# A change to a kernel

A Trainium2 kernel in Tile. Each change is traced through the code before it is run; then its result is given, and at the end why.

## The inputs

From the reference program:

~~~python
kernel_name = 'mk_prb_d1_jaxref_r4_b26716'
_drawn_inputs = setup_inputs
def setup_inputs(seed: int=0):
    np.random.seed(seed)
    _w = jnp.asarray
    def _L0_attn_setup():
        import jax, jax.numpy as jnp
        import numpy as np
        import math
        D_MODEL = 512
        NUM_HEADS = 16
        HEAD_DIM = D_MODEL // NUM_HEADS
        key = jax.random.key(seed)
        k_x, k_wqkv, k_bqkv, k_wo, k_bo = jax.random.split(key, 5)
        B, S = (2, 512)
        scale = 1.0 / math.sqrt(D_MODEL)
        return {'x': jax.random.normal(k_x, (B, S, D_MODEL), dtype=jnp.float32), 'w_qkv': jax.random.normal(k_wqkv, (3 * D_MODEL, D_MODEL), dtype=jnp.float32) * scale, 'b_qkv': jax.random.normal(k_bqkv, (3 * D_MODEL,), dtype=jnp.float32) * 0.01, 'w_out': jax.random.normal(k_wo, (D_MODEL, D_MODEL), dtype=jnp.float32) * scale, 'b_out': jax.random.normal(k_bo, (D_MODEL,), dtype=jnp.float32) * 0.01}
    _L0_attn_in = _L0_attn_setup()
    def _L0_ffn_setup():
        import jax, jax.numpy as jnp
        import numpy as np
        HIDDEN = 512
        INTER = 1408
        B, S = (2, 512)
        def _ternary(key, shape):
            return jax.random.randint(key, shape, -1, 2).astype(jnp.float32)
        key = jax.random.key(seed)
        ks = jax.random.split(key, 7)
        x = jax.random.normal(ks[0], (B, S, HIDDEN), dtype=jnp.float32)
        gate_w = _ternary(ks[1], (INTER, HIDDEN))
        up_w = _ternary(ks[2], (INTER, HIDDEN))
        down_w = _ternary(ks[3], (HIDDEN, INTER))
        gate_s = jax.random.uniform(ks[4], (INTER,), minval=0.01, maxval=0.1, dtype=jnp.float32)
        up_s = jax.random.uniform(ks[5], (INTER,), minval=0.01, maxval=0.1, dtype=jnp.float32)
        down_s = jax.random.uniform(ks[6], (HIDDEN,), minval=0.01, maxval=0.1, dtype=jnp.float32)
        return {'x': x, 'gate_w': gate_w, 'up_w': up_w, 'down_w': down_w, 'gate_s': gate_s, 'up_s': up_s, 'down_s': down_s}
    _L0_ffn_in = _L0_ffn_setup()
    _d = {'L0_attn_x': _L0_attn_in['x'], 'L0_attn_w_qkv': _L0_attn_in['w_qkv'], 'L0_attn_b_qkv': _L0_attn_in['b_qkv'], 'L0_attn_w_out': _L0_attn_in['w_out'], 'L0_attn_b_out': _L0_attn_in['b_out'], 'L0_ffn_gate_w': _L0_ffn_in['gate_w'], 'L0_ffn_up_w': _L0_ffn_in['up_w'], 'L0_ffn_down_w': _L0_ffn_in['down_w'], 'L0_ffn_gate_s': _L0_ffn_in['gate_s'], 'L0_ffn_up_s': _L0_ffn_in['up_s'], 'L0_ffn_down_s': _L0_ffn_in['down_s']}
    _x0 = _d['L0_attn_x']
    _d['L0_attn_x'] = jax.random.normal(jax.random.fold_in(jax.random.key(seed), 1), (16, 512, 512), dtype=_x0.dtype)
    del _x0
    return _d
def setup_inputs(seed=0):
    import zlib
    import numpy as np
    out = dict(_drawn_inputs(seed))
    spreads = {}
    factors = {'L0_attn_b_qkv': 8.0, 'L0_attn_b_out': 8.0}
    for name, (base, spread) in spreads.items():
        noise = np.random.default_rng([zlib.crc32(name.encode()), seed]).standard_normal(out[name].shape)
        drawn = base * np.exp(spread * noise) if base else spread * noise
        out[name] = jnp.asarray(drawn.astype(out[name].dtype))
    for name, factor in factors.items():
        out[name] = (out[name] * factor).astype(out[name].dtype)
    return out
~~~

## The kernel

This version passes the check below.

~~~python
import math
from contextlib import ExitStack
import concourse.bass as bass
import concourse.tile as tile
from concourse import mybir
from concourse.masks import make_identity
from concourse._compat import with_exitstack
F16 = mybir.dt.float16
F32 = mybir.dt.float32
I32 = mybir.dt.int32
AF = mybir.ActivationFunctionType
ALU = mybir.AluOpType
AX = mybir.AxisListType
PSUM = bass.MemoryType.PSUM
NB, S, D = 16, 512, 512
H, HD = 16, 32
I = 1408
P = 128
KC = D // P
IC = I // P
NT = S // P
NG = H // 4
EPS = 1e-5
KROW = 99
def newton_rsqrt(nc, y, v, t):
    yi = y.bitcast(I32)
    nc.vector.tensor_scalar(yi, v.bitcast(I32), 1, None, ALU.logical_shift_right)
    nc.vector.tensor_scalar(yi, yi, -1, 0x5F3759DF, ALU.mult, ALU.add)
    for _ in range(3):
        nc.vector.scalar_tensor_tensor(t, v, -0.5, y, ALU.mult, ALU.mult)
        nc.vector.tensor_tensor(t, t, y, ALU.mult)
        nc.vector.scalar_tensor_tensor(y, t, 1.5, y, ALU.add, ALU.mult)
@with_exitstack
def fast_path(ctx, tc, good, x, wqkvT, bqk, bv, woT, bo, wgT, wuT, wdT, gs, us, dsc, out):
    nc = tc.nc
    pool = lambda name, **kw: ctx.enter_context(tc.tile_pool(name=name, bufs=1, **kw))
    cp = pool("const")
    wk = pool("work")
    pp = pool("psum", space=PSUM)
    def tmp32(name, tag="tmp32", bufs=4):
        return wk.tile([P, 512], F32, tag=tag, name=name, bufs=bufs)
    def tmp16(name):
        return wk.tile([P, 512], F16, tag="tmp16", name=name, bufs=4)
    def mm(name, dt=F32):
        return pp.tile([P, 512], dt, tag="mm", name=name, bufs=3)
    ident = cp.tile([P, P], F32, name="ident")
    make_identity(nc, ident)
    ident16 = cp.tile([P, P], F16, name="ident16")
    nc.vector.tensor_copy(ident16, ident)
    sel = cp.tile([32, 4, P], F16, name="sel")
    sel16 = cp.tile([32, 16], F32, name="sel16")
    nc.vector.tensor_tensor(sel16, ident[0:32, 0:16], ident[0:32, 16:32], ALU.add)
    nc.vector.tensor_copy(
        sel.rearrange("p i (j d) -> p (i j) d", j=4), sel16.unsqueeze(2).to_broadcast([32, 16, 32])
    )
    mask = cp.tile([P, 512], mybir.dt.bfloat16, name="mask")
    nc.gpsimd.memset(mask, 0.0)
    nc.gpsimd.affine_select(
        mask[:, 384:512], mask[:, 384:512], [[-1, P]], ALU.is_ge, -1e30, base=0, channel_multiplier=1
    )
    bqk_c = cp.tile([P, 8], F32, name="bqk_c")
    nc.sync.dma_start(bqk_c, bqk)
    nc.vector.tensor_scalar(bqk_c[:, 0:4], bqk_c[:, 0:4], 16.0 / math.sqrt(HD), None, ALU.mult)
    nc.vector.tensor_scalar(bqk_c[:, 4:8], bqk_c[:, 4:8], 8.0, None, ALU.mult)
    bv_b = cp.tile([P, 512], F32, name="bv_b")
    nc.sync.dma_start(bv_b, bv.partition_broadcast(P))
    nc.vector.tensor_scalar(bv_b, bv_b, 32.0, None, ALU.mult)
    bo_b = cp.tile([P, 512], F32, name="bo_b")
    nc.sync.dma_start(bo_b, bo.partition_broadcast(P))
    ds_b = cp.tile([P, 512], F32, name="ds_b")
    nc.sync.dma_start(ds_b, dsc.partition_broadcast(P))
    flags = cp.tile([P, 48], F32, name="flags")
    vmin = cp.tile([P, NT], F32, name="vmin")
    nc.gpsimd.memset(vmin, 3e38)
    gsus = tmp32("gsus")
    gs_c, us_c = gsus[:, 0:IC], gsus[:, IC : 2 * IC]
    nc.sync.dma_start(gs_c, gs)
    nc.sync.dma_start(us_c, us)
    def absmax(col, src, axis=AX.X):
        nc.vector.tensor_reduce(flags[:, col : col + 1], src, axis, ALU.max, apply_absolute_value=True)
    absmax(42, bqk_c[:, 0:4])
    absmax(43, bqk_c[:, 4:8])
    absmax(44, bv_b)
    absmax(45, gs_c)
    absmax(46, us_c)
    gt_c = cp.tile([P, IC], F32, name="gt_c")
    nc.vector.tensor_scalar(gt_c, gs_c, 2.0 ** -11, None, ALU.mult)
    gu_c = cp.tile([P, IC], F32, name="gu_c")
    nc.vector.scalar_tensor_tensor(gu_c, gs_c, 2.0 ** -17, us_c, ALU.mult, ALU.mult)
    NS = 2
    QSt = [cp.tile([P, 4, 512], F16, name=f"QS{n}") for n in range(NS)]
    KSt = [cp.tile([P, 4, 512], F16, name=f"KS{n}") for n in range(NS)]
    for n in range(NS):
        nc.gpsimd.memset(KSt[n][96:99], 2.0 ** -9)
        nc.gpsimd.memset(KSt[n][96:98], 4.0)
        nc.gpsimd.memset(KSt[n][96:97], 8192.0)
    wq_h = cp.tile([P, KC, 3 * D], F16, name="wq_h")
    wq_l = cp.tile([P, KC, 3 * D], F16, name="wq_l")
    wo_h = cp.tile([P, KC, D], F16, name="wo_h")
    wo_l = cp.tile([P, KC, D], F16, name="wo_l")
    wg = cp.tile([P, KC, I], F16, name="wg")
    wu = cp.tile([P, KC, I], F16, name="wu")
    wd = cp.tile([P, IC, D], F16, name="wd")
    def load_split(src, h, l, name):
        n = src.shape[1]
        t = tmp32(name)
        nc.sync.dma_start(t[:, :n], src)
        nc.scalar.mul(h, t[:, :n], 256.0)
        nc.vector.scalar_tensor_tensor(l, t[:, :n], 256.0, h, ALU.mult, ALU.subtract)
    def load_exact(src, h, col, name):
        n = src.shape[1]
        t = tmp32(name)
        nc.sync.dma_start(t[:, :n], src)
        nc.scalar.copy(h, t[:, :n])
        nc.vector.scalar_tensor_tensor(
            t[:, :n], t[:, :n], 1.0, h, ALU.mult, ALU.not_equal, accum_out=flags[:, col : col + 1]
        )
    def load_wqkv(part):
        for kc in range(KC):
            load_split(
                wqkvT[kc * P : (kc + 1) * P, part * 512 : part * 512 + 512],
                wq_h[:, kc, part * 512 : part * 512 + 512],
                wq_l[:, kc, part * 512 : part * 512 + 512],
                f"wst_{part}_{kc}",
            )
    def load_wo():
        for kc in range(KC):
            load_split(woT[kc * P : (kc + 1) * P, :], wo_h[:, kc, :], wo_l[:, kc, :], f"wo_{kc}")
    def load_gu(c0):
        c1 = min(c0 + 512, I)
        for kc in range(KC):
            load_exact(wgT[kc * P : (kc + 1) * P, c0:c1], wg[:, kc, c0:c1], 3 * kc + c0 // 512, f"wg_{kc}_{c0}")
            load_exact(wuT[kc * P : (kc + 1) * P, c0:c1], wu[:, kc, c0:c1], 12 + 3 * kc + c0 // 512, f"wu_{kc}_{c0}")
    def load_wd():
        for ic in range(IC):
            load_exact(wdT[ic * P : (ic + 1) * P, :], wd[:, ic, :], 24 + ic, f"wd_{ic}")
    events = []
    def at(when, fn, *a):
        events.append((when, len(events), fn, a))
    class Fill:
        def __init__(self):
            self.items, self.total = [], 0.0
        def pe(self, dur, fn, *a):
            self.items.append((dur, fn, a))
            self.total += dur
        def after(self, lag, fn, *a):
            self.items.append((None, fn, a, lag))
        def place(self, t0, length):
            t, k = t0, length / max(self.total, 1e-9)
            for it in self.items:
                if it[0] is None:
                    at(t + it[3], it[1], *it[2])
                else:
                    at(t, it[1], *it[2])
                    t += it[0] * k
    def mm_group(f, ps, ops, piece=4):
        n = len(ops)
        def run(k0, k1):
            for k in range(k0, k1):
                l, r = ops[k]()
                nc.tensor.matmul(ps(), l, r, start=(k == 0), stop=(k == n - 1))
        for k0 in range(0, n, piece):
            k1 = min(k0 + piece, n)
            f.pe(0.2135 * (k1 - k0), run, k0, k1)
    class Lazy:
        def __init__(self, make):
            self.make, self.t = make, None
        def __call__(self):
            if self.t is None:
                self.t = self.make()
            return self.t
    st = [dict() for _ in range(NB)]
    grp = {}
    def ln_load(b):
        s = st[b]
        s["xs"] = []
        for tb in range(NT):
            xc = wk.tile([P, 512], F32, tag="xc", name=f"xc_{b}_{tb}", bufs=4)
            nc.sync.dma_start(xc, x[b, tb * P : (tb + 1) * P, :])
            s["xs"].append(xc)
        s["mv"] = wk.tile([P, NT, 2], F32, tag="mv", name=f"mv_{b}", bufs=2)
        s["bs"] = wk.tile([P, NT, 6], F32, tag="bs", name=f"bs_{b}", bufs=1)
    def ln_stat(b, tb):
        s = st[b]
        nc.vector.bn_stats(s["bs"][:, tb, :], s["xs"][tb])
        nc.vector.bn_aggr(s["mv"][:, tb, :], s["bs"][:, tb, :])
    def ln_rstd(b):
        s = st[b]
        v, y, t = (wk.tile([P, NT], F32, tag="ln_" + n, name=f"ln_{n}_{b}", bufs=1) for n in "vyt")
        nc.vector.tensor_scalar(v, s["mv"][:, :, 1], EPS, 2.0 ** -20, ALU.add, ALU.mult)
        nc.vector.tensor_tensor(vmin, vmin, s["mv"][:, :, 1], ALU.min)
        newton_rsqrt(nc, y, v, t)
        s["rstd"] = y
    def ln_norm(b, tb):
        s = st[b]
        xc = s["xs"][tb]
        nc.vector.tensor_scalar(
            xc, xc, s["mv"][:, tb, 0:1], s["rstd"][:, tb : tb + 1], ALU.subtract, ALU.mult
        )
    def ln_tr(f, b, kc):
        s = st[b]
        ps = Lazy(lambda: mm(f"lnT_{b}_{kc}"))
        def tr():
            if kc == 0:
                s["xh"] = wk.tile([P, KC, 512], F16, tag="xh", name=f"xh_{b}", bufs=2)
                s["xl"] = wk.tile([P, KC, 512], F16, tag="xl", name=f"xl_{b}", bufs=2)
            for tb in range(NT):
                nc.tensor.transpose(
                    ps()[:, tb * P : (tb + 1) * P], s["xs"][tb][:, kc * P : (kc + 1) * P], ident
                )
        f.pe(0.45, tr)
        f.after(0.3, lambda: nc.scalar.copy(s["xh"][:, kc, :], ps()))
        f.after(1.0, lambda: nc.vector.tensor_tensor(s["xl"][:, kc, :], ps(), s["xh"][:, kc, :], ALU.subtract))
    def qk_proj(f, b, g, which):
        s = st[b]
        off = which * 512 + g * P
        nm = f"{b}_{g}_{which}"
        ps = Lazy(lambda: mm("qk_" + nm))
        t = Lazy(lambda: tmp32("qkt_" + nm))
        h = Lazy(lambda: tmp16("qkh_" + nm))
        l = Lazy(lambda: tmp16("qkl_" + nm))
        mm_group(
            f,
            ps,
            [
                (lambda w=w, xx=xx, kc=kc: (w[:, kc, off : off + P], s[xx][:, kc, :]))
                for w, xx in ((wq_h, "xh"), (wq_h, "xl"), (wq_l, "xh"))
                for kc in range(KC)
            ],
        )
        sc = 2.0 ** -14 / math.sqrt(HD) if which == 0 else 2.0 ** -15
        bias = bqk_c[:, 4 * which + g : 4 * which + g + 1]
        f.after(0.3, lambda: nc.scalar.activation(t(), ps(), AF.Identity, bias=bias, scale=sc))
        f.after(1.2, lambda: nc.vector.tensor_copy(h(), t()))
        f.after(1.8, lambda: nc.gpsimd.tensor_tensor(l(), t(), h(), ALU.subtract))
        s[("qk", g, which)] = (h, l)
    def qk_place(b, g):
        slot = (b * NG + g) % NS
        for which in (0, 1):
            h, l = st[b].pop(("qk", g, which))
            dst = (QSt if which == 0 else KSt)[slot]
            order = (h, h, l) if which == 0 else (h, l, h)
            for r, src in enumerate(order):
                nc.sync.dma_start(dst[32 * r : 32 * r + 32], src())
    def v_proj(f, b, tb):
        s = st[b]
        ps = Lazy(lambda: mm(f"v_{b}_{tb}"))
        t = Lazy(lambda: tmp32(f"vt_{b}_{tb}"))
        if tb == 0:
            s["vh"] = Lazy(lambda: wk.tile([P, NT, 512], F16, tag="vh", name=f"vh_{b}", bufs=2))
            s["vl"] = Lazy(lambda: wk.tile([P, NT, 512], F16, tag="vl", name=f"vl_{b}", bufs=2))
        mm_group(
            f,
            ps,
            [
                (lambda w=w, xx=xx, kc=kc: (s[xx][:, kc, tb * P : (tb + 1) * P], w[:, kc, 1024:1536]))
                for xx, w in (("xh", wq_h), ("xh", wq_l), ("xl", wq_h))
                for kc in range(KC)
            ],
        )
        def cast():
            nc.vector.scalar_tensor_tensor(t(), ps(), 2.0 ** -13, bv_b, ALU.mult, ALU.add)
            nc.vector.tensor_copy(s["vh"]()[:, tb, :], t())
        f.after(0.3, cast)
        f.after(
            1.5, lambda: nc.gpsimd.tensor_tensor(s["vl"]()[:, tb, :], t(), s["vh"]()[:, tb, :], ALU.subtract)
        )
    def s1_step(when, b, g, j, i):
        slot = (b * NG + g) % NS
        c = j * 4 + i
        n = (i + 1) * P
        ps = Lazy(lambda: pp.tile([P, 512], F32, tag="s1", name=f"s1_{b}_{g}_{j}_{i}", bufs=2))
        d = grp[(b, g)]
        def score():
            nc.tensor.matmul(
                ps()[:, :n],
                QSt[slot][0:96, j, i * P : (i + 1) * P],
                KSt[slot][0:96, j, 0:n],
                start=True,
                stop=True,
            )
        def rowmax():
            nc.vector.tensor_tensor_reduce(
                ps()[:, :n], ps()[:, :n], mask[:, 512 - n :], -(2.0 ** -7), 3e38, ALU.add, ALU.min,
                d["negm"]()[:, c : c + 1],
            )
        def rowsum():
            nc.scalar.activation(
                ps()[:, :n], ps()[:, :n], AF.Exp, bias=d["negm"]()[:, c : c + 1], scale=-1.0,
                accum_out=d["den"]()[:, c : c + 1],
            )
        at(when, score)
        at(when + 0.35, rowmax)
        at(when + 0.55 + 0.15 + 0.001 * n, rowsum)
    def s1_fin(when, b, g):
        slot = (b * NG + g) % NS
        d = grp[(b, g)]
        nm = f"{b}_{g}"
        pc = Lazy(lambda: wk.tile([P, 80], F16, tag="pc", name="pc_" + nm, bufs=1))
        ps = Lazy(lambda: pp.tile([P, 512], F16, tag="s2", name="mT_" + nm, bufs=2))
        mT = Lazy(lambda: wk.tile([80, P], F16, tag="mT", name="mTs_" + nm, bufs=2))
        def pieces():
            p, negm, den = pc(), d["negm"](), d["den"]()
            r1 = wk.tile([P, 16], F32, tag="r1", name="r1_" + nm, bufs=1)
            r2 = wk.tile([P, 16], F32, tag="r2", name="r2_" + nm, bufs=1)
            rd = wk.tile([P, 16], F32, tag="rd", name="rd_" + nm, bufs=1)
            nc.vector.tensor_scalar(p[:, 32:48], negm, 2.0 ** -6, None, ALU.mult)
            nc.vector.scalar_tensor_tensor(r1, p[:, 32:48], -64.0, negm, ALU.mult, ALU.add)
            nc.vector.tensor_scalar(p[:, 48:64], r1, 32.0, None, ALU.mult)
            nc.vector.scalar_tensor_tensor(r2, p[:, 48:64], -(2.0 ** -5), r1, ALU.mult, ALU.add)
            nc.vector.tensor_scalar(p[:, 64:80], r2, 2.0 ** 16, None, ALU.mult)
            nc.vector.reciprocal(
                rd.rearrange("p (i j) -> p j i", i=4), den.rearrange("p (j i) -> p j i", i=4)
            )
            nc.vector.tensor_scalar(p[:, 0:16], rd, 512.0, None, ALU.mult)
            nc.vector.scalar_tensor_tensor(p[:, 16:32], rd, 512.0, p[:, 0:16], ALU.mult, ALU.subtract)
        def place():
            nc.vector.tensor_copy(mT(), ps()[:80, :P])
            nc.sync.dma_start(QSt[slot][96:99].rearrange("p j (i c) -> p (j i) c", i=4), mT()[32:80])
            d["rT"] = mT()[0:32]
        at(when, pieces)
        at(when + 1.2, lambda: nc.tensor.transpose(ps()[:80, :P], pc(), ident16))
        at(when + 1.5, place)
    def s2_step(when, b, g, kb, js):
        d = grp[(b, g)]
        slot = (b * NG + g) % NS
        nm = f"{b}_{g}_{kb}_{js[0]}"
        n = S - kb * P
        w = n * len(js)
        ps = Lazy(lambda: pp.tile([P, 512], F32, tag="s2", name="s2_" + nm, bufs=2))
        p32 = Lazy(lambda: tmp32("p_" + nm, "p32", 3))
        ph = Lazy(lambda: wk.tile([P, 512], F16, tag="ph", name="ph_" + nm, bufs=7))
        pl = Lazy(lambda: wk.tile([P, 512], F16, tag="pl", name="pl_" + nm, bufs=7))
        def score():
            for u, j in enumerate(js):
                nc.tensor.matmul(
                    ps()[:, u * n : (u + 1) * n],
                    KSt[slot][0:KROW, j, kb * P : (kb + 1) * P],
                    QSt[slot][0:KROW, j, kb * P : 512],
                    start=True,
                    stop=True,
                )
        def causal():
            dg = p32()[:, :w].rearrange("p (u n) -> p u n", n=n)[:, :, 0:P]
            nc.gpsimd.affine_select(
                dg, dg, [[0, len(js)], [1, P]], ALU.is_ge, 0.0, base=0, channel_multiplier=-1
            )
        at(when, score)
        at(when + 0.35, lambda: nc.scalar.activation(p32()[:, :w], ps()[:, :w], AF.Exp, scale=2.0 ** -7))
        at(when + 0.95, causal)
        at(when + 1.5, lambda: nc.scalar.mul(ph()[:, :w], p32()[:, :w], 2.0 ** 15))
        at(
            when + 2.1,
            lambda: nc.vector.scalar_tensor_tensor(
                pl()[:, :w], p32()[:, :w], 2.0 ** 15, ph()[:, :w], ALU.mult, ALU.subtract
            ),
        )
        for u, j in enumerate(js):
            d[("p", kb, j)] = tuple(
                (lambda z=z, u=u: z()[:, u * n : (u + 1) * n]) for z in (ph, pl)
            )
    def av_step(when, b, g, kb):
        d = grp[(b, g)]
        def run(ps_i, vn, pi):
            for j in range(4):
                f = g * P + j * 32
                nc.tensor.matmul(
                    d["av"]()[j * 32 : (j + 1) * 32, kb * P : 512],
                    st[b][vn]()[:, kb, f : f + 32],
                    d[("p", kb, j)][pi](),
                    start=(kb == 0 and ps_i == 0),
                    stop=(kb == 3 and ps_i == 2),
                    skip_group_check=True,
                )
        for ps_i, (vn, pi) in enumerate((("vh", 0), ("vl", 0), ("vh", 1))):
            at(when + 0.3 * ps_i, run, ps_i, vn, pi)
    def av_fin(when, b, g):
        d = grp[(b, g)]
        nm = f"{b}_{g}"
        R = Lazy(lambda: pp.tile([P, 512], F32, tag="s2", name="R_" + nm, bufs=2))
        r = Lazy(lambda: tmp32("Rs_" + nm, "r32", 1))
        oh = Lazy(lambda: wk.tile([P, 512], F16, tag="oh", name="oh_" + nm, bufs=5))
        ol = Lazy(lambda: wk.tile([P, 512], F16, tag="ol", name="ol_" + nm, bufs=5))
        def spread():
            for i in range(4):
                nc.tensor.matmul(R()[:, i * P : (i + 1) * P], sel[:, i, :], d["rT"], start=True, stop=True)
        at(when - 1.3, spread)
        at(when - 0.9, lambda: nc.scalar.copy(r(), R()))
        at(
            when + 0.3,
            lambda: nc.vector.scalar_tensor_tensor(r(), d["av"](), 2.0 ** -24, r(), ALU.mult, ALU.mult),
        )
        at(when + 1.2, lambda: nc.scalar.copy(oh(), r()))
        at(when + 1.9, lambda: nc.gpsimd.tensor_tensor(ol(), r(), oh(), ALU.subtract))
        st[b][("o", g)] = (oh, ol)
    def ffn_chunk(f, b, ic):
        s = st[b]
        nm = f"{b}_{ic}"
        pg = Lazy(lambda: mm("g_" + nm))
        pu = Lazy(lambda: mm("u_" + nm))
        t = Lazy(lambda: tmp32("ft_" + nm))
        hh = Lazy(lambda: wk.tile([P, 512], F16, tag="hh", name="hh_" + nm, bufs=11))
        hl = Lazy(lambda: wk.tile([P, 512], F16, tag="hl", name="hl_" + nm, bufs=11))
        s[("hd", ic)] = (hh, hl)
        ops = lambda w: [
            (lambda xx=xx, kc=kc: (w[:, kc, ic * P : (ic + 1) * P], s[xx][:, kc, :]))
            for kc in range(KC)
            for xx in ("xh", "xl")
        ]
        mm_group(f, pg, ops(wg))
        f.after(0.3, lambda: nc.scalar.activation(t(), pg(), AF.Tanh, scale=gt_c[:, ic : ic + 1]))
        f.after(1.1, lambda: nc.vector.scalar_tensor_tensor(t(), t(), 1.0, pg(), ALU.add, ALU.mult))
        mm_group(f, pu, ops(wu))
        f.after(
            0.3,
            lambda: nc.vector.scalar_tensor_tensor(t(), pu(), gu_c[:, ic : ic + 1], t(), ALU.mult, ALU.mult),
        )
        f.after(1.2, lambda: nc.scalar.copy(hh(), t()))
        f.after(2.0, lambda: nc.gpsimd.tensor_tensor(hl(), t(), hh(), ALU.subtract))
    def down_tile(f, b, tb):
        s = st[b]
        ps = Lazy(lambda: mm(f"dn_{b}_{tb}"))
        xr = Lazy(lambda: wk.tile([P, 512], F32, tag="xr", name=f"xr_{b}_{tb}", bufs=1))
        y = Lazy(lambda: wk.tile([P, 512], F32, tag="y", name=f"y_{b}_{tb}", bufs=4))
        s[("y", tb)] = y
        f.after(0.0, lambda: nc.sync.dma_start(xr(), x[b, tb * P : (tb + 1) * P, :]))
        f.after(2.5, lambda: nc.gpsimd.tensor_tensor(xr(), xr(), bo_b, ALU.add))
        mm_group(
            f,
            ps,
            [
                (lambda ic=ic, u=u: (s[("hd", ic)][u]()[:, tb * P : (tb + 1) * P], wd[:, ic, :]))
                for ic in range(IC)
                for u in range(2)
            ],
        )
        f.after(
            0.3, lambda: nc.vector.scalar_tensor_tensor(y(), ps(), 2.0 ** -4, ds_b, ALU.mult, ALU.mult)
        )
        f.after(1.1, lambda: nc.gpsimd.tensor_tensor(y(), y(), xr(), ALU.add))
    def out_tile(f, b, tb):
        s = st[b]
        ps = Lazy(lambda: mm(f"op_{b}_{tb}"))
        mm_group(
            f,
            ps,
            [
                (lambda g=g, u=u, w=w: (s[("o", g)][u]()[:, tb * P : (tb + 1) * P], w[:, g, :]))
                for g in range(NG)
                for u, w in ((0, wo_h), (0, wo_l), (1, wo_h))
            ],
        )
        f.after(
            0.3,
            lambda: nc.vector.scalar_tensor_tensor(
                s[("y", tb)](), ps(), 2.0 ** -13, s[("y", tb)](), ALU.mult, ALU.add
            ),
        )
        f.after(1.2, lambda: nc.sync.dma_start(out[b, tb * P : (tb + 1) * P, :], s[("y", tb)]()))
    ranges = cp.tile([P, 44], F32, name="ranges")
    rng_src = [(wq_h, kc, 512 * k) for k in range(3) for kc in range(KC)]
    rng_src += [(wo_h, kc, 0) for kc in range(KC)]
    rng_cols = {38: (0, 4), 39: (4, 8), 40: (8, 12), 41: (12, 16)}
    for col, w in ((35, wg), (36, wu), (37, wd)):
        k0 = len(rng_src)
        if w is wd:
            rng_src += [(w, ic, 0) for ic in range(IC)]
        else:
            rng_src += [(w, kc, c0) for kc in range(KC) for c0 in (0, 704)]
        rng_cols[col] = (k0, len(rng_src))
    def weight_range(k):
        w, a, c0 = rng_src[k]
        n = 704 if (w is wg or w is wu) else 512
        nc.vector.tensor_reduce(
            ranges[:, k : k + 1], w[:, a, c0 : c0 + n], AX.X, ALU.max, apply_absolute_value=True
        )
    def count_good():
        for col, (k0, k1) in rng_cols.items():
            nc.vector.tensor_reduce(flags[:, col : col + 1], ranges[:, k0:k1], AX.X, ALU.max)
        nc.vector.tensor_reduce(flags[:, 47:48], vmin, AX.X, ALU.min, negate=True)
        ps = mm("flagT")
        nc.tensor.transpose(ps[:48, :P], flags, ident)
        m = cp.tile([48, 1], F32, name="flag_max")
        nc.vector.tensor_reduce(m, ps[:48, :P], AX.X, ALU.max)
        ps1 = mm("flagR")
        nc.tensor.transpose(ps1[:1, :48], m, ident[:48, :48])
        lim = tmp32("limits")[:1, :144].rearrange("o (k n) -> o k n", k=3)
        lo, hi, ok = lim[:, 0, :], lim[:, 1, :], lim[:, 2, :]
        nc.gpsimd.memset(lo, -3e38)
        nc.gpsimd.memset(lo[:, 38:42], 4.0)
        nc.gpsimd.memset(lo[:, 45:47], 2.0 ** -6)
        nc.gpsimd.memset(hi, 0.0)
        nc.gpsimd.memset(hi[:, 35:38], 1.0)
        nc.gpsimd.memset(hi[:, 38:42], 256.0)
        nc.gpsimd.memset(hi[:, 42:43], 64 * 16.0 / math.sqrt(HD))
        nc.gpsimd.memset(hi[:, 43:44], 64 * 8.0)
        nc.gpsimd.memset(hi[:, 44:45], 64 * 32.0)
        nc.gpsimd.memset(hi[:, 45:47], 0.12)
        nc.gpsimd.memset(hi[:, 47:48], -(2.0 ** -40))
        nc.vector.tensor_tensor(lo, ps1[:1, :48], lo, ALU.is_ge)
        nc.vector.tensor_tensor(hi, ps1[:1, :48], hi, ALU.is_le)
        nc.vector.tensor_tensor(ok, lo, hi, ALU.mult)
        nc.vector.tensor_reduce(lo[:, 0:1], ok, AX.X, ALU.add)
        nc.vector.tensor_copy(good, lo[:, 0:1])
    NSLOT = NB * NG
    start = 0.0
    load_wqkv(0)
    load_wqkv(1)
    def attention_slot(s, t0, T):
        if s + 1 < NSLOT:
            b, g = divmod(s + 1, NG)
            grp[(b, g)] = dict(
                negm=Lazy(lambda: wk.tile([P, 16], F32, tag="negm", name=f"negm_{b}_{g}", bufs=2)),
                den=Lazy(lambda: wk.tile([P, 16], F32, tag="den", name=f"den_{b}_{g}", bufs=2)),
                av=Lazy(lambda: pp.tile([P, 512], F32, tag="av", name=f"av_{b}_{g}", bufs=1)),
            )
            for k in range(16):
                s1_step(t0 + T * 0.84 * k / 16, b, g, k // 4, k % 4)
            s1_fin(t0 + T * 0.84 + 1.2, b, g)
        if s >= 0:
            b, g = divmod(s, NG)
            t = t0 + 2.0
            dt = T * 0.80 / 11
            for kb in range(4):
                per = (1, 1, 2, 4)[kb]
                for j in range(0, 4, per):
                    s2_step(t, b, g, kb, tuple(range(j, j + per)))
                    t += dt
                av_step(t - dt + 3.4, b, g, kb)
            av_fin(t - dt + 4.7, b, g)
            if s + 2 < NSLOT:
                at(t - dt + 0.6, qk_place, *divmod(s + 2, NG))
    def fillers(s):
        f = Fill()
        b, g = divmod(s, NG)
        if s + 2 < NSLOT:
            for which in (0, 1):
                qk_proj(f, *divmod(s + 2, NG), which)
        if g == 1 and b > 0:
            for tb in range(NT):
                out_tile(f, b - 1, tb)
        if g == 1 and b + 1 < NB:
            for kc in range(KC):
                ln_tr(f, b + 1, kc)
        for ic in (range(6), range(6, 8), range(8, IC), ())[g]:
            ffn_chunk(f, b, ic)
        if g == 2 and b + 1 < NB:
            for tb in range(NT):
                v_proj(f, b + 1, tb)
        if g == 3:
            for tb in range(NT):
                down_tile(f, b, tb)
        return f
    ln_load(0)
    for tb in range(NT):
        ln_stat(0, tb)
    ln_rstd(0)
    for tb in range(NT):
        ln_norm(0, tb)
    f = Fill()
    for kc in range(KC):
        ln_tr(f, 0, kc)
    f.pe(1.5, lambda: None)
    for s in (0, 1):
        for which in (0, 1):
            qk_proj(f, 0, s, which)
        f.after(3.5, qk_place, 0, s)
    f.place(-30.0, 14.0)
    at(-25.0, load_wqkv, 2)
    f = Fill()
    for tb in range(NT):
        v_proj(f, 0, tb)
    f.place(-16.0, 15.0)
    for k, c0 in enumerate((0, 512, 1024)):
        at(-15.9 + 4 * k, load_gu, c0)
    at(0.0, load_wd)
    at(5.0, load_wo)
    attention_slot(-1, -16.0, 16.0)
    events.sort(key=lambda e: e[:2])
    for _, _, fn, a in events:
        fn(*a)
    del events[:]
    for s in range(NSLOT):
        b, g = divmod(s, NG)
        f = fillers(s)
        T = f.total + 7.4
        attention_slot(s, start, T)
        f.place(start, T)
        if g == 0 and b + 1 < NB:
            at(start, ln_load, b + 1)
            for tb in range(NT):
                at(start + 8 + 4 * tb, ln_stat, b + 1, tb)
            at(start + 24, ln_rstd, b + 1)
            for tb in range(NT):
                at(start + 26 + 2 * tb, ln_norm, b + 1, tb)
        if s >= 8 and s - 8 < len(rng_src):
            at(start + 0.5 * T, weight_range, s - 8)
        if s == NSLOT - 2:
            at(start, count_good)
        start += T
    f = Fill()
    for tb in range(NT):
        out_tile(f, NB - 1, tb)
    f.place(start + 3.0, 12.0)
    events.sort(key=lambda e: e[:2])
    with tc.manual_schedule(engines={mybir.EngineType.PE}):
        for _, _, fn, a in events:
            fn(*a)
@with_exitstack
def general_path(ctx, tc, x, wqkvT, bqk, bv, woT, bo, wgT, wuT, wdT, gs, us, dsc, out):
    nc = tc.nc
    pool = lambda name, n, **kw: ctx.enter_context(tc.tile_pool(name=name, bufs=n, **kw))
    cp, wk, tp = pool("g_const", 1), pool("g_work", 1), pool("g_tmp", 2)
    pp = pool("g_psum", 2, space=PSUM)
    mm = lambda name: pp.tile([P, 512], F32, tag="mm", name=name)
    ident = cp.tile([P, P], F32, name="g_ident")
    make_identity(nc, ident)
    mask = cp.tile([P, 512], F32, name="g_mask")
    nc.gpsimd.memset(mask, 0.0)
    nc.gpsimd.affine_select(
        mask[:, 384:512], mask[:, 384:512], [[-1, P]], ALU.is_ge, -3e38, base=0, channel_multiplier=1
    )
    wq_s = cp.tile([P, KC, 3 * D], F32, name="g_wq")
    wo_s = cp.tile([P, KC, D], F32, name="g_wo")
    wg_s = cp.tile([P, KC, I], F32, name="g_wg")
    wu_s = cp.tile([P, KC, I], F32, name="g_wu")
    wd_s = cp.tile([P, IC, D], F32, name="g_wd")
    for dst, src in ((wq_s, wqkvT), (wo_s, woT), (wg_s, wgT), (wu_s, wuT), (wd_s, wdT)):
        nc.sync.dma_start(dst, src.rearrange("(k p) f -> p k f", p=P))
    b_c = cp.tile([P, 8], F32, name="g_bqk")
    gs_c = cp.tile([P, IC], F32, name="g_gs")
    us_c = cp.tile([P, IC], F32, name="g_us")
    for dst, src in ((b_c, bqk), (gs_c, gs), (us_c, us)):
        nc.sync.dma_start(dst, src)
    bv_b = cp.tile([P, 512], F32, name="g_bv")
    bo_b = cp.tile([P, 512], F32, name="g_bo")
    ds_b = cp.tile([P, 512], F32, name="g_ds")
    for dst, src in ((bv_b, bv), (bo_b, bo), (ds_b, dsc)):
        nc.sync.dma_start(dst, src.partition_broadcast(P))
    with tc.For_i(0, NB, 1) as b:
        xT = wk.tile([P, KC, 512], F32, name="g_xT")
        qk = wk.tile([P, 8, 512], F32, name="g_qk")
        v = wk.tile([P, NT, 512], F32, name="g_v")
        o = wk.tile([P, KC, 512], F32, name="g_o")
        hd = wk.tile([P, IC, 512], F32, name="g_hd")
        for tb in range(NT):
            xc = tp.tile([P, 512], F32, name=f"g_x{tb}", tag="t")
            nc.sync.dma_start(xc, x[bass.ds(b, 1), tb * P : (tb + 1) * P, :].rearrange("o p f -> (o p) f"))
            bs = tp.tile([P, 6], F32, name=f"g_bs{tb}", tag="bs")
            mv = tp.tile([P, 2], F32, name=f"g_mv{tb}", tag="mv")
            r = tp.tile([P, 3], F32, name=f"g_r{tb}", tag="r")
            nc.vector.bn_stats(bs, xc)
            nc.vector.bn_aggr(mv, bs)
            nc.vector.tensor_scalar(r[:, 0:1], mv[:, 1:2], EPS, None, ALU.add)
            newton_rsqrt(nc, r[:, 1:2], r[:, 0:1], r[:, 2:3])
            nc.vector.tensor_scalar(xc, xc, mv[:, 0:1], r[:, 1:2], ALU.subtract, ALU.mult)
            ps = mm(f"g_tr{tb}")
            for kc in range(KC):
                nc.tensor.transpose(ps[:, kc * P : (kc + 1) * P], xc[:, kc * P : (kc + 1) * P], ident)
            nc.scalar.copy(
                xT[:, :, tb * P : (tb + 1) * P], ps.rearrange("p (k n) -> p k n", k=KC)
            )
        for c in range(8):
            ps = mm(f"g_qk{c}")
            for kc in range(KC):
                nc.tensor.matmul(
                    ps, wq_s[:, kc, c * P : (c + 1) * P], xT[:, kc, :], start=(kc == 0), stop=(kc == KC - 1)
                )
            nc.scalar.activation(qk[:, c, :], ps, AF.Identity, bias=b_c[:, c : c + 1])
        for tb in range(NT):
            ps = mm(f"g_v{tb}")
            for kc in range(KC):
                nc.tensor.matmul(
                    ps,
                    xT[:, kc, tb * P : (tb + 1) * P],
                    wq_s[:, kc, 2 * D : 3 * D],
                    start=(kc == 0),
                    stop=(kc == KC - 1),
                )
            nc.vector.tensor_tensor(v[:, tb, :], ps, bv_b, ALU.add)
        for c in range(KC):
            av = pp.tile([P, 512], F32, tag="av", name=f"g_av{c}")
            for j in range(4):
                rows = slice(32 * j, 32 * j + 32)
                for i in range(NT):
                    n = (i + 1) * P
                    tag = f"{c}_{j}_{i}"
                    ps = mm(f"g_s{tag}")
                    nc.tensor.matmul(
                        ps[:, :n],
                        qk[rows, c, i * P : (i + 1) * P],
                        qk[rows, 4 + c, 0:n],
                        start=True,
                        stop=True,
                        tile_position=(32 * j, 0),
                    )
                    sc = tp.tile([P, 512], F32, tag="t", name=f"g_sc{tag}")
                    m = tp.tile([P, 2], F32, tag="m", name=f"g_m{tag}")
                    nc.vector.scalar_tensor_tensor(
                        sc[:, :n], ps[:, :n], 1.0 / math.sqrt(HD), mask[:, 512 - n :], ALU.mult, ALU.add
                    )
                    nc.vector.tensor_reduce(m[:, 0:1], sc[:, :n], AX.X, ALU.max, negate=True)
                    nc.scalar.activation(
                        sc[:, :n], sc[:, :n], AF.Exp, bias=m[:, 0:1], accum_out=m[:, 1:2]
                    )
                    nc.vector.reciprocal(m[:, 1:2], m[:, 1:2])
                    nc.vector.tensor_scalar(sc[:, :n], sc[:, :n], m[:, 1:2], None, ALU.mult)
                    pt = mm(f"g_pt{tag}")
                    for kb in range(i + 1):
                        nc.tensor.transpose(
                            pt[:, kb * P : (kb + 1) * P], sc[:, kb * P : (kb + 1) * P], ident
                        )
                    pT = tp.tile([P, 512], F32, tag="pT", name=f"g_pT{tag}")
                    nc.scalar.copy(pT[:, :n], pt[:, :n])
                    for kb in range(i + 1):
                        nc.tensor.matmul(
                            av[rows, i * P : (i + 1) * P],
                            v[:, kb, c * P + 32 * j : c * P + 32 * j + 32],
                            pT[:, kb * P : (kb + 1) * P],
                            start=(kb == 0),
                            stop=(kb == i),
                            skip_group_check=True,
                        )
            nc.vector.tensor_copy(o[:, c, :], av)
        for ic in range(IC):
            pss = []
            for nm, w in (("g", wg_s), ("u", wu_s)):
                ps = mm(f"g_f{nm}{ic}")
                for kc in range(KC):
                    nc.tensor.matmul(
                        ps, w[:, kc, ic * P : (ic + 1) * P], xT[:, kc, :], start=(kc == 0), stop=(kc == KC - 1)
                    )
                pss.append(ps)
            t = tp.tile([P, 512], F32, tag="t", name=f"g_t{ic}")
            e = tp.tile([P, 512], F32, tag="pT", name=f"g_e{ic}")
            nc.vector.tensor_scalar(t, pss[0], gs_c[:, ic : ic + 1], 0.5, ALU.mult, ALU.mult)
            nc.scalar.activation(e, t, AF.Tanh)
            nc.vector.scalar_tensor_tensor(t, e, 1.0, t, ALU.add, ALU.mult)
            nc.vector.scalar_tensor_tensor(hd[:, ic, :], pss[1], us_c[:, ic : ic + 1], t, ALU.mult, ALU.mult)
        for tb in range(NT):
            tok = slice(tb * P, (tb + 1) * P)
            ps = mm(f"g_dn{tb}")
            for ic in range(IC):
                nc.tensor.matmul(ps, hd[:, ic, tok], wd_s[:, ic, :], start=(ic == 0), stop=(ic == IC - 1))
            po = mm(f"g_op{tb}")
            for kc in range(KC):
                nc.tensor.matmul(po, o[:, kc, tok], wo_s[:, kc, :], start=(kc == 0), stop=(kc == KC - 1))
            y = tp.tile([P, 512], F32, tag="t", name=f"g_y{tb}")
            xr = tp.tile([P, 512], F32, tag="pT", name=f"g_xr{tb}")
            nc.sync.dma_start(xr, x[bass.ds(b, 1), tok, :].rearrange("o p f -> (o p) f"))
            nc.vector.tensor_tensor(xr, xr, bo_b, ALU.add)
            nc.vector.tensor_tensor(xr, po, xr, ALU.add)
            nc.vector.tensor_tensor(y, ps, ds_b, ALU.mult)
            nc.vector.tensor_tensor(y, y, xr, ALU.add)
            nc.sync.dma_start(out[bass.ds(b, 1), tok, :].rearrange("o p f -> (o p) f"), y)
def _program(tc, a, out):
    nc = tc.nc
    pick = lambda q, bq: (a["x"], a[q], a[bq]) + tuple(
        a[k] for k in ("bv", "woT", "bo", "wgT", "wuT", "wdT", "gs", "us", "dsc")
    )
    with tc.tile_pool(name="flag", bufs=1) as fp:
        good = fp.tile([1, 1], I32, name="good")
        fast_path(tc, good, *pick("wqkvP", "bqkP"), out)
        n = nc.values_load(good, min_val=0, max_val=48)
        with tc.If(n < 48):
            general_path(tc, *pick("wqkvT", "bqk"), out)
def kernel(**inputs):
    import numpy as np
    import concourse.bacc as bacc
    from concourse.bass_utils import run_bass_kernel_spmd
    a = {k.split("_", 1)[1]: np.asarray(v) for k, v in inputs.items()}
    def perm(w):
        qk = w[:1024].reshape(8, 4, 32, -1).swapaxes(1, 2).reshape(1024, -1)
        return np.concatenate([qk, w[1024:].reshape(512, -1)], 0)
    bq = a["attn_b_qkv"]
    feeds = [
        ("x", a["attn_x"]),
        ("wqkvP", perm(a["attn_w_qkv"]).T),
        ("wqkvT", a["attn_w_qkv"].T),
        ("bqkP", perm(bq)[:1024].reshape(8, 128).T),
        ("bqk", bq[:1024].reshape(8, 128).T),
        ("bv", bq[1024:]),
        ("woT", a["attn_w_out"].T),
        ("bo", a["attn_b_out"]),
        ("wgT", a["ffn_gate_w"].T),
        ("wuT", a["ffn_up_w"].T),
        ("wdT", a["ffn_down_w"].T),
        ("gs", a["ffn_gate_s"].reshape(IC, P).T),
        ("us", a["ffn_up_s"].reshape(IC, P).T),
        ("dsc", a["ffn_down_s"]),
    ]
    nc = bacc.Bacc("TRN2", target_bir_lowering=False, num_devices=1)
    arrays, aps = {}, []
    for (name, v) in feeds:
        v = np.ascontiguousarray(v)
        arrays["in_" + name] = v
        aps.append(nc.dram_tensor("in_" + name, v.shape, mybir.dt.from_np(v.dtype), kind="ExternalInput").ap())
    o = nc.dram_tensor("out_0", (NB, S, D), F32, kind="ExternalOutput").ap()
    with tile.TileContext(nc, schedule_with_timeline_sim=True) as tc:
        _program(tc, dict(zip((n for n, _ in feeds), aps)), o)
    r = run_bass_kernel_spmd(nc, [arrays], core_ids=[0])
    return r.results[0]["out_0"]
~~~

## The check

Each version is built for the chip and then run in the instruction-level simulator with its race detector on. The run must end, and the outputs must be finite and agree with the reference within bounds. A version can fail by a data race, a semaphore race, a deadlock, NaN or inf, wrong values, a read of memory that it has not written, or a refusal by the build. The simulator fills memory that was never written with NaN and refuses most reads of bytes that still belong to an earlier tile. Tile gives a tile its slot at its first write; tiles of one tag take their slots in the order in which the code first writes them, while other ready work may be reordered; a deadlock over slots is found when the kernel is built. The race detector takes semaphore waits and drains, with what follows from them, as order. Queue order serves between TensorE's matmuls and transposes, except in the row-tile case below; on another engine it does not order a compute instruction's write after an earlier compute instruction's read, whatever the distance. It also counts as data races, when nothing orders them, two engines on one PSUM bank and 32-partition quadrant, reads included; two matmuls from different row tiles of one tiling mode into one bank and quadrant; and two Pool instructions in which different Q7 cores both read or both write the same 16 partitions, the cores being counted from each operand's start partition. A wait on an engine's compute instruction covers its earlier compute instructions. Most reads of SBUF or PSUM bytes last written under another tensor's name are refused, padding included.

## Change 1, to the kernel above

~~~diff
--- before.py
+++ after.py
@@ -59,34 +59,35 @@
         mask[:, 384:512], mask[:, 384:512], [[-1, P]], ALU.is_ge, -1e30, base=0, channel_multiplier=1
     )
     bqk_c = cp.tile([P, 8], F32, name="bqk_c")
-    nc.sync.dma_start(bqk_c, bqk)
-    nc.vector.tensor_scalar(bqk_c[:, 0:4], bqk_c[:, 0:4], 16.0 / math.sqrt(HD), None, ALU.mult)
-    nc.vector.tensor_scalar(bqk_c[:, 4:8], bqk_c[:, 4:8], 8.0, None, ALU.mult)
     bv_b = cp.tile([P, 512], F32, name="bv_b")
-    nc.sync.dma_start(bv_b, bv.partition_broadcast(P))
-    nc.vector.tensor_scalar(bv_b, bv_b, 32.0, None, ALU.mult)
     bo_b = cp.tile([P, 512], F32, name="bo_b")
-    nc.sync.dma_start(bo_b, bo.partition_broadcast(P))
     ds_b = cp.tile([P, 512], F32, name="ds_b")
-    nc.sync.dma_start(ds_b, dsc.partition_broadcast(P))
+    gt_c = cp.tile([P, IC], F32, name="gt_c")
+    gu_c = cp.tile([P, IC], F32, name="gu_c")
     flags = cp.tile([P, 48], F32, name="flags")
     vmin = cp.tile([P, NT], F32, name="vmin")
     nc.gpsimd.memset(vmin, 3e38)
-    gsus = tmp32("gsus")
-    gs_c, us_c = gsus[:, 0:IC], gsus[:, IC : 2 * IC]
-    nc.sync.dma_start(gs_c, gs)
-    nc.sync.dma_start(us_c, us)
     def absmax(col, src, axis=AX.X):
         nc.vector.tensor_reduce(flags[:, col : col + 1], src, axis, ALU.max, apply_absolute_value=True)
-    absmax(42, bqk_c[:, 0:4])
-    absmax(43, bqk_c[:, 4:8])
-    absmax(44, bv_b)
-    absmax(45, gs_c)
-    absmax(46, us_c)
-    gt_c = cp.tile([P, IC], F32, name="gt_c")
-    nc.vector.tensor_scalar(gt_c, gs_c, 2.0 ** -11, None, ALU.mult)
-    gu_c = cp.tile([P, IC], F32, name="gu_c")
-    nc.vector.scalar_tensor_tensor(gu_c, gs_c, 2.0 ** -17, us_c, ALU.mult, ALU.mult)
+    def small_constants():
+        nc.sync.dma_start(bqk_c, bqk)
+        nc.sync.dma_start(bv_b, bv.partition_broadcast(P))
+        gsus = tmp32("gsus", "r32", 1)
+        gs_c, us_c = gsus[:, 0:IC], gsus[:, IC : 2 * IC]
+        nc.sync.dma_start(gs_c, gs)
+        nc.sync.dma_start(us_c, us)
+        nc.sync.dma_start(bo_b, bo.partition_broadcast(P))
+        nc.sync.dma_start(ds_b, dsc.partition_broadcast(P))
+        nc.vector.tensor_scalar(bqk_c[:, 0:4], bqk_c[:, 0:4], 16.0 / math.sqrt(HD), None, ALU.mult)
+        nc.vector.tensor_scalar(bqk_c[:, 4:8], bqk_c[:, 4:8], 8.0, None, ALU.mult)
+        nc.vector.tensor_scalar(bv_b, bv_b, 32.0, None, ALU.mult)
+        absmax(42, bqk_c[:, 0:4])
+        absmax(43, bqk_c[:, 4:8])
+        absmax(44, bv_b)
+        absmax(45, gs_c)
+        absmax(46, us_c)
+        nc.vector.tensor_scalar(gt_c, gs_c, 2.0 ** -11, None, ALU.mult)
+        nc.vector.scalar_tensor_tensor(gu_c, gs_c, 2.0 ** -17, us_c, ALU.mult, ALU.mult)
     NS = 2
     QSt = [cp.tile([P, 4, 512], F16, name=f"QS{n}") for n in range(NS)]
     KSt = [cp.tile([P, 4, 512], F16, name=f"KS{n}") for n in range(NS)]
@@ -101,39 +102,30 @@
     wg = cp.tile([P, KC, I], F16, name="wg")
     wu = cp.tile([P, KC, I], F16, name="wu")
     wd = cp.tile([P, IC, D], F16, name="wd")
-    def load_split(src, h, l, name):
-        n = src.shape[1]
-        t = tmp32(name)
-        nc.sync.dma_start(t[:, :n], src)
-        nc.scalar.mul(h, t[:, :n], 256.0)
-        nc.vector.scalar_tensor_tensor(l, t[:, :n], 256.0, h, ALU.mult, ALU.subtract)
-    def load_exact(src, h, col, name):
-        n = src.shape[1]
-        t = tmp32(name)
-        nc.sync.dma_start(t[:, :n], src)
-        nc.scalar.copy(h, t[:, :n])
-        nc.vector.scalar_tensor_tensor(
-            t[:, :n], t[:, :n], 1.0, h, ALU.mult, ALU.not_equal, accum_out=flags[:, col : col + 1]
-        )
+    stage_tags = (["tmp32"] * 4 + ["y"] * 4 + ["p32"] * 3 + ["xr"]) * 2
+    stage_bufs = dict(tmp32=4, y=4, p32=3, xr=1)
+    def load_split(src, h, l, name, tag):
+        t = tmp32(name, tag, stage_bufs[tag])
+        nc.sync.dma_start(t, src)
+        nc.scalar.mul(h, t, 256.0)
+        nc.vector.scalar_tensor_tensor(l, t, 256.0, h, ALU.mult, ALU.subtract)
     def load_wqkv(part):
+        cols = slice(part * 512, part * 512 + 512)
         for kc in range(KC):
             load_split(
-                wqkvT[kc * P : (kc + 1) * P, part * 512 : part * 512 + 512],
-                wq_h[:, kc, part * 512 : part * 512 + 512],
-                wq_l[:, kc, part * 512 : part * 512 + 512],
-                f"wst_{part}_{kc}",
+                wqkvT[kc * P : (kc + 1) * P, cols], wq_h[:, kc, cols], wq_l[:, kc, cols], f"wq_{part}_{kc}",
+                stage_tags.pop(0),
             )
-    def load_wo():
-        for kc in range(KC):
-            load_split(woT[kc * P : (kc + 1) * P, :], wo_h[:, kc, :], wo_l[:, kc, :], f"wo_{kc}")
+    def load_wo(kc):
+        load_split(woT[kc * P : (kc + 1) * P, :], wo_h[:, kc, :], wo_l[:, kc, :], f"wo_{kc}", "y")
     def load_gu(c0):
         c1 = min(c0 + 512, I)
-        for kc in range(KC):
-            load_exact(wgT[kc * P : (kc + 1) * P, c0:c1], wg[:, kc, c0:c1], 3 * kc + c0 // 512, f"wg_{kc}_{c0}")
-            load_exact(wuT[kc * P : (kc + 1) * P, c0:c1], wu[:, kc, c0:c1], 12 + 3 * kc + c0 // 512, f"wu_{kc}_{c0}")
-    def load_wd():
-        for ic in range(IC):
-            load_exact(wdT[ic * P : (ic + 1) * P, :], wd[:, ic, :], 24 + ic, f"wd_{ic}")
+        for dst, src in ((wg, wgT), (wu, wuT)):
+            nc.gpsimd.dma_start(dst[:, :, c0:c1], src[:, c0:c1].rearrange("(k p) f -> p k f", p=P))
+    def load_wd(i0, i1):
+        nc.gpsimd.dma_start(
+            wd[:, i0:i1, :], wdT[i0 * P : i1 * P, :].rearrange("(k p) f -> p k f", p=P)
+        )
     events = []
     def at(when, fn, *a):
         events.append((when, len(events), fn, a))
@@ -457,6 +449,20 @@
             ),
         )
         f.after(1.2, lambda: nc.sync.dma_start(out[b, tb * P : (tb + 1) * P, :], s[("y", tb)]()))
+    exact_src = [
+        (w, src, kc, c0, min(512, I - c0))
+        for w, src in ((wg, wgT), (wu, wuT))
+        for kc in range(KC)
+        for c0 in (0, 512, 1024)
+    ] + [(wd, wdT, ic, 0, 512) for ic in range(IC)]
+    def weight_exact(k):
+        w, src, a, c0, n = exact_src[k]
+        t = wk.tile([P, 512], F32, tag="xr", name=f"exact_{k}", bufs=1)
+        nc.sync.dma_start(t[:, :n], src[a * P : (a + 1) * P, c0 : c0 + n])
+        nc.vector.scalar_tensor_tensor(
+            t[:, :n], t[:, :n], 1.0, w[:, a, c0 : c0 + n], ALU.mult, ALU.not_equal,
+            accum_out=flags[:, k : k + 1],
+        )
     ranges = cp.tile([P, 44], F32, name="ranges")
     rng_src = [(wq_h, kc, 512 * k) for k in range(3) for kc in range(KC)]
     rng_src += [(wo_h, kc, 0) for kc in range(KC)]
@@ -503,16 +509,14 @@
         nc.vector.tensor_reduce(lo[:, 0:1], ok, AX.X, ALU.add)
         nc.vector.tensor_copy(good, lo[:, 0:1])
     NSLOT = NB * NG
-    start = 0.0
-    load_wqkv(0)
-    load_wqkv(1)
     def attention_slot(s, t0, T):
         if s + 1 < NSLOT:
             b, g = divmod(s + 1, NG)
+            nm = f"{b}_{g}"
             grp[(b, g)] = dict(
-                negm=Lazy(lambda: wk.tile([P, 16], F32, tag="negm", name=f"negm_{b}_{g}", bufs=2)),
-                den=Lazy(lambda: wk.tile([P, 16], F32, tag="den", name=f"den_{b}_{g}", bufs=2)),
-                av=Lazy(lambda: pp.tile([P, 512], F32, tag="av", name=f"av_{b}_{g}", bufs=1)),
+                negm=Lazy(lambda: wk.tile([P, 16], F32, tag="negm", name="negm_" + nm, bufs=2)),
+                den=Lazy(lambda: wk.tile([P, 16], F32, tag="den", name="den_" + nm, bufs=2)),
+                av=Lazy(lambda: pp.tile([P, 512], F32, tag="av", name="av_" + nm, bufs=1)),
             )
             for k in range(16):
                 s1_step(t0 + T * 0.84 * k / 16, b, g, k // 4, k % 4)
@@ -542,7 +546,7 @@
         if g == 1 and b + 1 < NB:
             for kc in range(KC):
                 ln_tr(f, b + 1, kc)
-        for ic in (range(6), range(6, 8), range(8, IC), ())[g]:
+        for ic in (range(2 if b == 0 else 0, 6), range(6, 8), range(8, IC), ())[g]:
             ffn_chunk(f, b, ic)
         if g == 2 and b + 1 < NB:
             for tb in range(NT):
@@ -552,34 +556,41 @@
                 down_tile(f, b, tb)
         return f
     ln_load(0)
+    load_wqkv(0)
+    load_wqkv(1)
+    small_constants()
     for tb in range(NT):
         ln_stat(0, tb)
     ln_rstd(0)
     for tb in range(NT):
         ln_norm(0, tb)
+    load_wqkv(2)
+    for c0 in (0, 512, 1024):
+        load_gu(c0)
+    for i0 in (0, 4, 8):
+        load_wd(i0, min(i0 + 4, IC))
     f = Fill()
     for kc in range(KC):
         ln_tr(f, 0, kc)
     f.pe(1.5, lambda: None)
-    for s in (0, 1):
-        for which in (0, 1):
-            qk_proj(f, 0, s, which)
-        f.after(3.5, qk_place, 0, s)
-    f.place(-30.0, 14.0)
-    at(-25.0, load_wqkv, 2)
+    for which in (0, 1):
+        qk_proj(f, 0, 0, which)
+    f.after(3.5, qk_place, 0, 0)
+    f.place(0.0, f.total)
+    start = f.total
     f = Fill()
+    for which in (0, 1):
+        qk_proj(f, 0, 1, which)
+    f.after(3.5, qk_place, 0, 1)
     for tb in range(NT):
         v_proj(f, 0, tb)
-    f.place(-16.0, 15.0)
-    for k, c0 in enumerate((0, 512, 1024)):
-        at(-15.9 + 4 * k, load_gu, c0)
-    at(0.0, load_wd)
-    at(5.0, load_wo)
-    attention_slot(-1, -16.0, 16.0)
-    events.sort(key=lambda e: e[:2])
-    for _, _, fn, a in events:
-        fn(*a)
-    del events[:]
+    for ic in range(2):
+        ffn_chunk(f, 0, ic)
+    f.place(start, f.total + 2.3)
+    attention_slot(-1, start + 3.7, f.total + 1.6)
+    start += f.total + 5.3
+    for kc in range(KC):
+        at(start + 10 + 10 * kc, load_wo, kc)
     for s in range(NSLOT):
         b, g = divmod(s, NG)
         f = fillers(s)
@@ -595,6 +606,9 @@
                 at(start + 26 + 2 * tb, ln_norm, b + 1, tb)
         if s >= 8 and s - 8 < len(rng_src):
             at(start + 0.5 * T, weight_range, s - 8)
+        k = s - 8 - s // 4 + 2
+        if s >= 8 and g < 3 and k < len(exact_src):
+            at(start + 0.25 * T, weight_exact, k)
         if s == NSLOT - 2:
             at(start, count_good)
         start += T
~~~

### Trace

1. Hunks in order.
- Constants: the loads of `bqk_c`, `bv_b`, `bo_b`, `ds_b`, `gs` and `us`, with their scalings and `absmax`, move into `small_constants()`. `gsus` moves from tag `tmp32` to `r32` (bufs 1).
- Loaders: `load_split` takes a tag from `stage_tags`. `load_gu` and `load_wd` become casting DMAs on `nc.gpsimd`. `load_wo(kc)` stages in `y`.
- `weight_exact(k)`: new, staged in tag `xr`, writes `flags[:, k]`.
- `attention_slot`: the names come from `nm`. The old `start` and first loads go.
- `fillers`: batch 0, g 0 now runs chunks 2..5.
- Prologue: re-timed. Its events now run inside `manual_schedule` for PE.
- Slot loop: `weight_exact` at 0.25T.

2. Does each moved constant still get written before its first read? `small_constants()` is called after `load_wqkv(1)` and before any event runs. `bqk_c` is first read by `qk_proj`, `bv_b` by `v_proj`'s cast, `gt_c` and `gu_c` by `ffn_chunk`, and `bo_b` and `ds_b` by `down_tile`. All of these are events. `gs_c` and `us_c` are columns 0:22 of `gsus`; both are DMA-written and only those columns are read.

3. Tags and sizes. `r32` has bufs 1, `p32` 3, `y` 4 and `xr` 1, the same counts as `stage_bufs` and the existing users, all [P,512] F32. No tag is new, so no space is added. Three calls of `load_wqkv` pop 12 entries: tmp32 x4, y x4, p32 x3, xr. The list holds 24, so `pop(0)` never meets an empty list.

4. Is the casting DMA legal? `nc.gpsimd.dma_start(dst[:, :, c0:c1], ...)` goes F32 to F16. The Trainium skill's DMA page gives casting during a DMA to the GpSimd-issued path only, and this is that path. Shapes: `wgT[:, c0:c1]` is [512, n], rearranged to [128, 4, n] with n = 512, 512, 384. `wdT` gives [128, 4, 512] twice, then [128, 3, 512] for rows 1024..1407. The SBUF side steps partitions in dim 0 only, and later dims stay in the row (k step 1408 or 512). Runs are contiguous in the last dim, at most 512 data runs per DMA. That closes it. Coverage: `wg` columns 0..1407 and `wd` chunks 0..10, all written before the first `ffn_chunk`.

5. `weight_exact` indices: k = s - 8 - s//4 + 2.
- s=8 gives 0, s=9 gives 1, s=10 gives 2; g=3 is skipped.
- s=12 gives 3, s=16 gives 6, a middle s=32 gives 18.
- s=53 gives 53-8-13+2 = 34, the last. s=54 gives 35 and stops.

`exact_src` has 12+12+11 = 35 entries. Flags 0..34 are thus all written before `count_good` at s=62; 35..41 and 47 come from `count_good`, 42..46 from `absmax`. The transpose of `flags` meets no unwritten column. Widths are 512, 512, 384, and reads and writes use `:n`.

6. First prologue fill, `f.place(0.0, f.total)`, k=1. Transposes are at 0, 0.45, 0.9, 1.35. The last `xh` copy is at 2.1 and the last `xl` at 1.8+1.0 = 2.8. The first qk matmul is at 1.8+1.5 = 3.3. Is any operand read before it is traced as written? No, 2.8 < 3.3. `qk_proj` 0 ends at 5.86 and 1 at 8.42; the last `l` is at 10.22; `qk_place(0,0)` at 11.92. `start` = 8.42.

7. Second fill: total = 5.12 + 10.25 + 6.83 = 22.2, length 24.5, k = 1.104. `qk_proj(0,1)` ends at 14.08, its last `l` at 15.88, `qk_place(0,1)` at 17.58. `v_proj` ends near 25.4 and the ffn chunks near 32.9.

Scores start at 8.42+3.7 = 12.12, after `qk_place(0,0)` at 11.92. The margin is 0.2, but the sort keeps it, and Tile makes the wait from trace order. They read rows 0:96, filled by three DMAs of 32 rows.

8. Finish of group (0,0): T = 23.8, step 1.25. The k=15 score is at 30.86 and its `rowsum` at 32.07. `s1_fin` is at 12.12+20.0+1.2 = 33.3, the transpose at 34.5, the QS rows 96:99 at 34.8. The new `start` is 8.42+22.2+5.3 = 35.9 and the first `s2_step` is at 37.9, reading `0:KROW` = 99 rows. KS rows 96:99 come from the early memsets. The order holds.

9. With PE now held to trace order in the prologue, can a slot wait form a cycle? Tag `mm` has 3 slots. The fourth transpose waits for `lnT_0_0`'s two readers, which need only `xh` and `xl`. A `qk` or `v` PSUM tile is released by an operation that needs a `tmp32` slot, and those are released by casts without PE. `ft` holds `tmp32` until `pu`, while `pu` needs an `mm` slot from an earlier tile whose readers do not need `pu`. `tmp16` has 4 slots: group (0,0)'s four are freed by `qk_place` at 11.92, and the next `h` is at 8.42+2.83+1.2 = 12.45. `s1` tiles end at their own `rowsum`. No cycle appears.

10. Slot 0: total = 5.12+13.66 = 18.8, T = 26.2. `qk_proj(0,2)` ends by 7.1 after `start`, its `l` by 8.9; `qk_place` is at 2+19.05+0.6 = 21.7. Chunks 0 and 1 come from the prologue and 2..5, 6..7, 8..10 from the slots, so `hd` holds all eleven for `down_tile`, with 11 `hh` slots.

11. `load_wo` at start+10, 20, 30, 40 falls in slots 0 and 1 (26.2 + 21.2 = 47.4). The first `out_tile` is at slot 5. The `y` order is stage, wo stage, then `y_0_*` in slot 3, each earlier set freed without PE.

12. Tag `xr`, one slot: at s=8 `exact_0` follows `xr_1_3`, whose last reader is traced about 1.1 after slot 7 ends, and 0.25T is later than that. At s=10 `exact_2` is finished with long before slot 3's `xr`. The DVE operation writes over its own input elementwise with `accum_out`, the form `load_exact` had. Where the first writes of two `xr_b_*` tiles overlap a pending reader, that reader is on Pool and does not need the later tile.

13. The `nm` closure: `nm` is not reassigned inside `attention_slot`, so the lazily made names are the intended group's. Values: ternary weights are exact in F16, and `gt_c` and `gu_c` keep their factors.

14. Weighing: no fault is established. The riskiest new access is the Pool-issued casting DMA into `wg`, `wu` and `wd`, closed by the cast rule and by the three chunks covering 1408 columns. Next is the `xr` slot shared between `weight_exact` and `down_tile`, closed by `g < 3` and 0.25T. What remains is a slot cycle from PE order in the prologue, which the traced times do not show. The forecast is a pass.

Verdict before the run: it passes the check (chance of passing: 87 in 100).

### Result

The version passed the check.

## Why change 1 passed

A near version read memory that it had not written, or went out of bounds:

~~~text
RuntimeError: Attempt to read data for sbuf tensor QS0_93 (id: 20) accessed memory that's uninitialized
~~~

From that version to this one:

~~~diff
--- before.py
+++ after.py
@@ -588,5 +588,5 @@
         ffn_chunk(f, 0, ic)
     f.place(start, f.total + 2.3)
-    attention_slot(-1, start + 3.0, f.total + 2.3)
+    attention_slot(-1, start + 3.7, f.total + 1.6)
     start += f.total + 5.3
     for kc in range(KC):
~~~

The tightest place is the first score against the first `qk_place`. The first fill totals 4·0.45 + 1.5 + 24·0.2135 = 8.424, so `f.after(3.5, qk_place, 0, 0)` is traced at 11.924. `attention_slot(-1, start + 3.7, f.total + 1.6)` puts the first `score()` of group (0,0) at 12.124, which is 0.2 later. Its read of `QSt[slot][0:96, j, ...]` therefore comes after the DMAs `nc.sync.dma_start(dst[32 * r : 32 * r + 32], src())` in trace order. Tile then has a read-after-write to wait on.

The near version had `start + 3.0`, which is 11.424 and 0.5 before the placement. The score was traced with no earlier writer of rows 0:96, so no wait could be made. The message names `QS0_93`, slot 0, as uninitialized, which matches. That the reader is the k=0 score is likely: the near step is 24.504·0.84/16 = 1.286, so k=1 falls at 12.710, after the placement.

The deciding rule comes from the code and the tracing model: times in `at` only sort the trace, and a read-after-write dependency exists only on a write traced earlier. The message confirms the outcome.

On a chip. No chip run of this version is shown, and a pass in the simulator leaves that open.

The trace in hindsight. Step 7 decided it: 12.12 against 11.92, margin 0.2, exactly the order the near version broke. Step 14 left that margin unnamed and put the casting DMA first.

Step 12 is false in "long before slot 3's `xr`": `exact_2` is issued at s=10, and the next `down_tile` is in slot 11 (slot 3 lies earlier). The order claimed still holds, since 0.25T of slot 10 precedes slot 11.

The pass settles the doubt left in steps 9 and 14, a slot cycle from PE order in the prologue: the build found none. It also settles for the simulator the casting DMAs of step 4 and the `flags` coverage of step 5.

To carry over. When events are re-timed and sorted to give the trace order, compute for each first read the time of the write that feeds it. Here a 0.7 shift of the `attention_slot` start separates a tracked dependency from a read of unwritten `QS0`.
